# A change to a kernel

A Trainium2 kernel in raw Bass. Each change is traced through the code before it is run; then its result is given, and at the end why.

## The kernel

This version passes the check below. Parts that the changes do not touch are left out, as marked.

~~~python
import concourse.bass as bass
from concourse import mybir
from contextlib import ExitStack
F32 = mybir.dt.float32
I32 = mybir.dt.int32
BF16 = mybir.dt.bfloat16
F16 = mybir.dt.float16
ALU = mybir.AluOpType
ACT = mybir.ActivationFunctionType
AXX = mybir.AxisListType.X
ds = bass.ds
SP = mybir.EngineType.SP
DVE = mybir.EngineType.DVE
POOL = mybir.EngineType.Pool
def build(nc, x, src, dst, W1, b1, W2, b2, ln1_g, ln1_b, ln2_g, ln2_b, ei_w1, ei_b1, ei_w2, ei_b2,
          eu_w1, eu_b1, eu_w2, eu_b2, lne_g, lne_b, ew_w, ew_b, L1_W, L1_b, out):
    P = 128
    N, D = x.shape
    E = src.shape[0]
    NT = -(-N // P)
    NPAD = NT * P
# ... lines 22 to 24 left out
    GE = SUB * P
    U = 4
    G = -(-E // (GE * U)) * U
    STEPS = G // U
    EPAD = G * GE
    GP = STEPS
    WIN = 32
    MAXR = N // WIN + 1
    NALL = NPAD + WIN
# ... lines 34 to 37 left out
    CW = 11
    CGE = 2 * P
    CG = 26
    CB = -(-E // (CGE * CG))
    CMAXR = N // CW + 1
    CT = 25
    CELLS = NT * CW
    CN = CG * CW
    QG = G * GE // CGE
# ... lines 47 to 51 left out
    K = G * SUB
    CREDIT = 4
    LN_EPS = 1e-5
    def done(i):
        return i + 1 + CREDIT
    ctx = ExitStack()
    with ctx:
        sb = lambda n, s, d=F32: ctx.enter_context(nc.sbuf_tensor(n, s, d))
        sem = lambda n: ctx.enter_context(nc.semaphore(n))
        dram = lambda n, s, d=F32: nc.dram_tensor(n, s, d, kind="Internal").ap()
        rel_d = dram("rel_d", (EPAD,))
        span_d = dram("span_d", (G,), I32)
        base_d = dram("base_d", (G,), I32)
        deg_d = dram("deg_d", (2, NPAD))
        srcp_d = dram("srcp_d", (EPAD,), BF16)
        kept_d = dram("kept_d", (G, P, SUB * D))
# ... lines 68 to 73 stand in the diff
        tab_pr = dram("tab_pr", (NPAD, PR + D))
        tab_qs = dram("tab_qs", (NALL, PR))
        counts_sb = sb("counts", [P, NT * CN])
        x_sb = counts_sb[:, 0:NT * D].rearrange("p (t d) -> p t d", d=D)
# ... lines 78 to 83 stand in the diff
        assert 2 * U * SUB * (ED + D) <= NT * D and 2 * U * SUB * (PR + D) <= 2 * NT * D and WE <= P
        rows_kept = area[:, 0:2 * U * SUB * D].rearrange("p (s u e) -> p s u e", s=2, u=U)
# ... lines 86 to 101 left out
        pieces = sb("pieces", [P, 3 * NT * D // 2 + 2 * 2 * (P + CELLS + 1) // 2])
        h3 = pieces[:, 0:3 * NT * D // 2].bitcast(BF16).rearrange("p (k t d) -> p k t d", k=3, d=D)
# ... lines 104 to 125 left out
        srct = sb("srct", [P, K])
        iota_t = sb("iota_t", [P, HT])
        neg_p = sb("neg_p", [P, 1])
        s_off = sb("s_off", [P, 1])
# ... lines 130 to 135 stand in the diff
        tmpb = sb("tmpb", [P, K])
        idx = sb("idx", [P, 2, U * SUB], I32)
        o_idx = 3 * NT * D // 2 - K
        idx_all = pieces[:, o_idx:o_idx + K].bitcast(I32)
# ... lines 140 to 158 left out
        base_sb = sb("base_sb", [1, QG], I32)
        cell_ids = sb("cell_ids", [P, CELLS + 1], F16)
        part_ids = sb("part_ids", [P, P], BF16)
        staged_sums = sb("staged_sums", [P, 2, CN])
# ... lines 163 to 203 left out
        pb = lambda n: ctx.enter_context(nc.psum_tensor(n, [P, 512], F32))
        pt = [pb("pt0"), pb("pt1")]
        pu = [pb("pu0"), pb("pu1")]
        pz = [pb("pz0"), pb("pz1")]
        pd = [pb("pd0"), pb("pd1")]
        s_load = sem("loaded")
        s_store = sem("stored")
        s_pool = sem("pool_step")
        s_dve = sem("dve_step")
# ... lines 213 to 217 left out
        s_hotT = sem("hotT_ready")
        s_hot = sem("hot_ready")
        s_t = sem("t_done")
        s_relu = sem("t_relu_done")
        s_u = sem("u_done")
        s_urelu = sem("u_relu_done")
        s_z = sem("z_done")
        s_zcp = sem("z_copied")
        s_sum = sem("sum_done")
        s_acc = sem("acc_added")
        s_stage = sem("tile_staged")
        s_keep = [[sem(f"rows_kept{s}_{u}") for u in range(U)] for s in range(2)]
        s_sq = sem("distance_squared")
# ... lines 231 to 234 left out
        s_sig = sem("weights_made")
        s_sqrt = sem("root_done")
        s_kept = sem("weights_kept")
        s_hit = sem("one_hots_ready")
        s_built = sem("counts_built")
        s_count = sem("counts_copied")
        s_prod = sem("counts_times_rows")
        s_staged = sem("sums_staged")
# ... lines 243 to 263 left out
        s_cols = sem("index_columns_copied")
# ... lines 265 to 271 left out
        s_cast2 = sem("second_piece_made")
# ... lines 273 to 279 stand in the diff
        s_scaled2 = sem("x_scales")
        s_norm2 = sem("x_normalized")
        all_sems = [s_load, s_store, s_pool, s_dve, s_act, s_pe, s_idx, *sum(s_gat, []), *sum(s_win, []), s_hotT, s_hot, s_t,
                    s_relu, s_u, s_urelu, s_z, s_zcp, s_sum, s_acc, s_stage, s_sig, s_sqrt, s_kept,
                    *sum(s_keep, []), s_sq, s_oh, s_look, s_pick, s_w, s_hit, s_built, s_count, s_prod, s_staged, s_fold, s_pads, s_dsts, s_srcs, *s_x,
# ... lines 285 to 291 stand in the diff
            nc.gpsimd.sem_clear(range(all_sems[0].num, all_sems[0].num + len(all_sems)))
            nc.all_engine_barrier()
        def chain(eng, sm):
            n = [0]
            def link(ins):
                n[0] += 1
                ins.then_inc(sm, 1)
                eng.wait_ge(sm, n[0])
            return link
        GROW = U * GE
        FILL = 4
        SLOTS = U * SUB
        NF = SLOTS // FILL
# ... lines 305 to 317 left out
        ROUND = 1.5 * 2.0 ** 23
        gdst_i = acc[0:GP, 0:GROW].bitcast(I32)
        grel_q = acc[0:GP, 0:GROW]
        gdst = acc[0:GP, GROW:2 * GROW]
# ... lines 322 to 335 left out
        cell_cols = rawz
# ... lines 337 to 358 left out
        with nc.Block() as block:
# ... lines 360 to 380 left out
            def _(sp):
# ... lines 382 to 395 left out
                sp.dma_start(tab_q[NPAD:NALL, :], zeros[:, 0:ED]).then_inc(s_store, 16)
                sp.dma_start(tab_qs[NPAD:NALL, :], zeros[:, 0:PR]).then_inc(s_store, 16)
# ... lines 398 to 404 stand in the diff
                sp.wait_ge(s_span, 32)
                sp.dma_start(span_row, span_d.rearrange("(o g) -> o g", o=1)).then_inc(s_load, 16)
                sp.dma_start(base_sb[:, :], cspan_d.rearrange("(o g) -> o g", o=1)).then_inc(s_load, 16)
                rows_of = lambda d_: d_.rearrange("(p t) f -> p t f", t=NT)
                for k, (a, b) in enumerate(PIECES):
                    sp.wait_ge(s_norm, LAST_OF[k])
                    sp.dma_start(rows_of(tab_p)[:, a:b, ED:ED + D], h_sb[:, a:b, :]).then_inc(s_store, 16)
                    sp.wait_ge(s_tab, LAST_OF[k])
                    sp.dma_start(rows_of(tab_p)[:, a:b, 0:ED], big[:, a:b, 0:ED]).then_inc(s_store, 16)
                    sp.dma_start(rows_of(tab_q[0:NPAD, :])[:, a:b, :], big[:, a:b, ED:2 * ED]).then_inc(s_store, 16)
                sp.wait_ge(s_srcq, 7)
# ... lines 416 to 422 stand in the diff
                    act.dma_start(d_, s_).then_inc(s_weights, 16)
                load(w_pq[:, 0:ED], ei_w1[0:D, :])
# ... lines 425 to 529 left out
            def _(dve):
# ... lines 531 to 647 left out
                nc.vector.tensor_copy(wz[:, :], pd[1][:, 160:160 + ED + 1])
# ... lines 649 to 654 stand in the diff
                link(nc.vector.tensor_scalar(rounds_sb[:, 1:2], rounds_sb[:, 0:1], 5, None, ALU.arith_shift_right))
# ... lines 656 to 662 left out
                link(nc.vector.tensor_copy(rounds_sb[:, 3:4], top))
# ... lines 664 to 670 stand in the diff
                    sp.dma_start(base_sb[:, 0:G], base_d.rearrange("(o g) -> o g", o=1)).then_inc(s_load, 16)
                    sp.wait_ge(s_load, 16)
                @block.vector
                def _(dve):
                    nc.vector.tensor_copy(iota_row[:, :], iota_row0[:, :])
                    nc.vector.tensor_copy(iota_col[:, :], iota_col0[:, :])
# ... lines 677 to 684 stand in the diff
            link(nc.vector.tensor_scalar(iota_col[:, :], iota_col[:, :], float(WIN), None, ALU.add))
            link(nc.vector.tensor_scalar(base_sb[:, 0:G], base_sb[:, 0:G], WIN, NPAD, ALU.add, ALU.min))
# ... lines 687 to 711 left out
        def bases_of(eng, it):
            return nc.values_load_multi_w_load_instructions(
                base_sb[0:1, ds(it * U, U)], engines=(eng,), min_val=0, max_val=NALL - WIN)[1]
# ... lines 715 to 720 stand in the diff
            with nc.Block() as block:
                @block.sync
                def _(sp):
                    def windows_of(it, par, k, u, firsts):
                        i = it * U + u
                        sp.dma_start(rel_row[:, par, u, :],
                                     rel_d[ds(i * GE, GE)].rearrange("(o e) -> o e", o=1)
                                     .broadcast_to([WIN, GE])).then_inc(s_win[par][u], 16)
                        sp.dma_start(win[ED:WE, par, u, 0:width], wtab[ds(firsts[u], WIN), :]
                                     ).then_inc(s_win[par][u], 16)
                    def first_windows(it, par):
# ... lines 732 to 746 stand in the diff
                    with sp.Fori(0, (STEPS - 3) // 2) as q:
# ... lines 748 to 750 left out
                    for u in range(U):
                        keep_rows(sp, rows, STEPS - 2, 1, STEPS // 2 - 1, u, width)
# ... lines 753 to 759 stand in the diff
                @block.gpsimd
                def _(pool):
                    gather_rows(pool, rows, gtab, width + D, used)
                @block.vector
                def _(dve):
# ... lines 765 to 794 left out
                    def link(it, k, ins):
                        ins.then_inc(s_dve, 1)
                        dve.wait_ge(s_dve, it * LINKS + k)
# ... lines 798 to 814 left out
                    def hot_of(it):
                        dve.wait_ge(s_sum, done(it * U - 1))
                        nc.vector.tensor_tensor(
# ... lines 818 to 830 stand in the diff
                                                ALU.add).then_inc(s_acc, 1)
                    def step(it, par, k, behind, last):
                        if behind > 1:
                            keep_weights(it - 2)
                            firsts = bases_of(DVE, it - 2)
                        for u in range(U):
                            if update and not (last and u >= U - 2):
                                if u + 2 < U:
                                    hotT_of(it, par, k, u + 2)
# ... lines 840 to 845 stand in the diff
                                hot_of(it - 1)
                            if behind > 0 and update and u == 1:
# ... lines 848 to 854 stand in the diff
# ... lines 855 to 866 left out
                    for it in (STEPS - 2, STEPS - 1):
                        keep_weights(it)
                        firsts = bases_of(DVE, it)
# ... lines 870 to 874 left out
                def _(pe):
# ... lines 876 to 923 left out
                    def q_of(it, par, k, u):
                        i = it * U + u
                        pe.wait_ge(s_hotT, done(i))
                        pe.wait_ge(s_zcp, done(i - 2))
                        pe.wait_ge(s_gat[par][u], 16 * SUB * (k + 1))
                        pe.nop(nofuse=True)
                        for j in range(SUB):
# ... lines 931 to 940 stand in the diff
# ... lines 941 to 947 left out
# ... lines 948 to 954 stand in the diff
                        u_of(0, 0, 0)
                    step(0, 0, 0, True, False)
                    with pe.Fori(0, (STEPS - 3) // 2) as q:
                        step(2 * q + 1, 1, q, False, False)
# ... lines 959 to 969 stand in the diff
                        apart = uT[ED:WE, u % 2, :]
                        act.wait_ge(s_win[par][u], 32 * (k + 1))
                        act.wait_ge(s_hotT, done(i - 2))
                        nc.scalar.activation(apart, rel_row[:, par, u, :], ACT.Square, bias=iota_col[ED:WE, 0:1],
                                             scale=-1.0).then_inc(s_sq, 1)
# ... lines 975 to 991 left out
                    def relus(it, u):
# ... lines 993 to 998 left out
                        nc.scalar.activation(uT[:, u % 2, :], pu[u % 2][:, :], ACT.Relu,
                                             bias=eub1[:, 0:1]).then_inc(s_urelu, 1)
                    def next_indices(it, par, k):
                        for u in range(U):
                            act.wait_ge(s_gat[par][u], 16 * SUB * k)
# ... lines 1004 to 1013 stand in the diff
# ... lines 1014 to 1028 left out
                    with act.Fori(0, (STEPS - 3) // 2) as q:
                        step(2 * q + 1, 1, q, False)
# ... lines 1031 to 1036 stand in the diff
            end_stage()
            with nc.Block() as block:
                @block.vector
                def _(dve):
                    link = chain(dve, s_dve)
                    link(nc.vector.tensor_scalar(tmpb[:, :], rel[:, :], iota_row[:, 0:1], None, ALU.is_ge))
                    link(nc.vector.scalar_tensor_tensor(tmpb[:, :], rel[:, :], iota_row[:, WIN - 1:WIN], tmpb[:, :],
                                                        ALU.is_le, ALU.mult))
                    link(nc.vector.tensor_tensor(tmpb[:, :], tmpb[:, :], rawz[:, :], ALU.mult))
                    link(nc.vector.tensor_tensor(ew[:, :], ew[:, :], tmpb[:, :], ALU.add))
                    next_windows(dve, link)
            end_stage()
        def sum_kept_round(x_again=False):
# ... lines 1050 to 1065 left out
            with nc.Block() as block:
# ... lines 1067 to 1212 left out
                def _(pool):
# ... lines 1214 to 1216 left out
                    def step(it, par, k, before, left):
                        pool.wait_ge(s_staged, done(it))
                        firsts = bases_of(POOL, it)
# ... lines 1220 to 1227 left out
            with nc.Block() as block:
                @block.vector
                def _(dve):
# ... lines 1231 to 1237 stand in the diff
            with nc.Block() as block:
# ... lines 1239 to 1261 left out
                    def build(i, g):
                        pe.wait_ge(s_hit, done(i))
                        pe.wait_ge(s_count, done(i - 2))
                        for k, (t0, t1) in enumerate(halves):
                            for j in range(2):
                                last = nc.tensor.matmul(built[g % 2][k][:, 0:(t1 - t0) * CW], hit_p[:, g % 2, j, :],
                                                        hit_c[:, g % 2, j, t0 * CW:t1 * CW],
                                                        start=(j == 0), stop=(j == 1))
                        last.then_inc(s_built, 1)
# ... lines 1271 to 1280 left out
                    def batch(b, par, before):
                        for g in range(CG):
                            build(b * CG + g, g)
                            if before:
                                product(b - 1, 1 - par, g * NT // CG, (g + 1) * NT // CG)
# ... lines 1286 to 1293 left out
                def _(act):
# ... lines 1295 to 1304 left out
                    def stage_sums(b, par):
                        act.wait_ge(s_prod, done(b))
                        act.wait_ge(s_acc, done((b - 2) * CG + CG - 1 + CG))
                        nc.scalar.activation(staged_sums[:, par, :], pz[par][:, 0:CN], ACT.Copy).then_inc(s_staged, 1)
                    def batch(b, par, before):
                        act.wait_ge(s_prod, done(b - 2))
                        for g in range(CG):
                            take(b * CG + g, g, par)
                        if before:
                            stage_sums(b - 1, 1 - par)
# ... lines 1315 to 1319 left out
                    batch(CB - 1, 0, True)
# ... lines 1321 to 1349 stand in the diff
        def bc_rows(k, n):
# ... lines 1351 to 1427 left out
        def finish_first():
# ... lines 1429 to 1431 left out
            with nc.Block() as block:
                @block.gpsimd
                def _(pool):
                    for c in range(NC):
                        fetch_acc(pool, c, staged_)
# ... lines 1437 to 1535 left out
                def _(sp):
                    rows_of = lambda d_: d_.rearrange("(p t) f -> p t f", t=NT)
                    for k, (a, b) in enumerate(PIECES):
                        sp.wait_ge(s_aff, 2 * LAST_OF[k])
                        sp.dma_start(rows_of(tab_pr)[:, a:b, PR:PR + D], h_sb[:, a:b, :]).then_inc(s_store, 16)
                        sp.wait_ge(s_tab, LAST_OF[k])
                        sp.wait_ge(s_tab2, min(LAST_OF[k], NC - 1))
                        sp.dma_start(rows_of(tab_pr)[:, a:b, ED:PR], both[:, a:b, 0:D]).then_inc(s_store, 16)
                        sp.dma_start(rows_of(tab_qs[0:NPAD, :])[:, a:b, ED:PR], both[:, a:b, D:2 * D]).then_inc(s_store, 16)
                    sp.wait_ge(s_store, 16 * 3 * len(PIECES))
# ... lines 1546 to 1552 stand in the diff
                    def shift_x(c):
                        a, n = CHUNKS[c]
                        nc.gpsimd.tensor_tensor(x_sb[:, a:a + n, :], x_sb[:, a:a + n, :], bc_rows(5, n), ALU.add).then_inc(s_xb, 1)
                    def rest_of(c):
                        a, n = CHUNKS[c]
                        pool.wait_ge(s_cast, c + 1)
                        if c >= 2:
# ... lines 1560 to 1578 stand in the diff
                        rest_of(c)
# ... lines 1580 to 1600 left out
                def _(dve):
                    def affine(c):
# ... lines 1603 to 1609 left out
                        lane_statistics(dve, c, s_aff, 2, x_sb, lanes, s_stats2)
# ... lines 1611 to 1617 stand in the diff
                        a, n = CHUNKS[c]
                        dve.wait_ge(s_proj, c + 1)
# ... lines 1620 to 1627 stand in the diff
                        if c >= 1:
# ... lines 1629 to 1660 left out
                def _(act):
# ... lines 1662 to 1672 left out
                    def rows_of_last(c):
# ... lines 1674 to 1678 left out
                        last.then_inc(s_norm2, 1)
                        act.wait_ge(s_norm2, c + 1)
                        nc.scalar.activation(h3[:, 0, a:a + n, :], h_sb[:, a:a + n, :], ACT.Copy).then_inc(s_cast, 1)
# ... lines 1682 to 1688 stand in the diff
                        gelu(act, c)
# ... lines 1690 to 1707 left out
                    for c in range(HALF, NC + 1):
                        if c < NC:
                            rows_of_last(c)
                        if c > HALF:
                            copy_turned(act, c - 1, turned_)
# ... lines 1713 to 1725 stand in the diff
            norms, scales_ = s1, s2
            with nc.Block() as block:
                @block.gpsimd
                def _(pool):
                    for c in range(NC):
                        fetch_acc(pool, c, staged_)
                @block.tensor
                def _(pe):
                    for c in range(NC):
                        multiply_acc(pe, c, staged_, l1b[:, :])
# ... lines 1736 to 1800 left out
                def _(sp):
                    for k, (a, b) in enumerate(PIECES):
                        sp.dma_start(x_sb[:, a:b, :], x_d.rearrange("(p t) d -> p t d", t=NT)[:, a:b, :]).then_inc(s_x[k], 16)
                    for k, (a, b) in enumerate(PIECES):
                        sp.wait_ge(s_tab, LAST_OF[k])
                        x_parts(sp, out, a, b, s_store, False)
                    sp.wait_ge(s_store, sum(X_PARTS))
        def transpose_project(source, weight=None, width=D, into=None, add=False, to_acc=False):
# ... lines 1809 to 1815 left out
            with nc.Block() as block:
# ... lines 1817 to 1828 left out
                    def product(b, par, n):
                        if not to_acc:
                            pe.wait_ge(s_dve, done(b))
                            pe.wait_ge(s_act, done(b - 2))
                            for k in range(n):
                                last = nc.tensor.matmul(pu[par][:, k * P:k * P + width],
                                                        turned[:, par, k * P:(k + 1) * P], weight,
                                                        start=True, stop=True)
                            last.then_inc(s_u, 1)
# ... lines 1838 to 1868 left out
                def _(act):
# ... lines 1870 to 1894 left out
# ... lines 1895 to 1905 stand in the diff
                    for h in range(2):
                        sp.dma_start(dinv_h[h * HP:(h + 1) * HP, :],
                                     deg_d[0, :].rearrange("(p t) -> p t", t=HT)).then_inc(s_load, 16)
                    sp.wait_ge(s_load, 64)
# ... lines 1910 to 1925 left out
                def _(act):
                    act.wait_ge(s_load, 64)
# ... lines 1928 to 1950 stand in the diff
# ... lines 1951 to 1968 left out
~~~

## The check

Each version is built for the chip and then run in the instruction-level simulator with its race detector on. The run must end, and the outputs must be finite and agree with the reference within bounds. A version can fail by a data race, a semaphore race, a deadlock, NaN or inf, wrong values, a read of memory that it has not written, or a refusal by the build. The simulator fills memory that was never written with NaN and refuses most reads of bytes that still belong to an earlier tile.

## Change 1, to the kernel above

~~~diff
--- before.py
+++ after.py
@@ -68,6 +68,9 @@
         cbase_d = dram("cbase_d", (QG,), I32)
         cspan_d = dram("cspan_d", (QG,), I32)
         cell_d = dram("cell_d", (P, K))
+        pos_d = dram("pos_d", (P, K))
+        part_d = dram("part_d", (P, K))
+        counts_d = dram("counts_d", (QG, P, CELLS), BF16)
         x_d = dram("x_d", (NPAD, D))
         tab_p = dram("tab_p", (NPAD, ED + D))
         tab_q = dram("tab_q", (NALL, ED))
@@ -78,6 +81,9 @@
         h_sb = sb("h_sb", [P, NT, D])
         area = counts_sb[:, NT * D:2 * NT * D]
         counts = counts_sb[:, :].bitcast(BF16).rearrange("p (b t n) -> p b t n", b=2, t=NT)
+        counts_in = counts_sb[:, :].bitcast(BF16).rearrange("p (b g c) -> p b g c", b=2, g=CG)
+        HG = 2 * GE // CGE
+        staged_counts = area[:, 0:2 * U // 2 * HG * CELLS // 2].bitcast(BF16).rearrange("p (s g c) -> p s g c", s=U, g=HG)
         big = area[:, :].rearrange("p (t d) -> p t d", d=D)
         rows_first = counts_sb[:, 0:2 * U * SUB * (ED + D)].rearrange("p (s u j f) -> p s u j f", s=2, u=U, j=SUB)
         rows_again = counts_sb[:, 0:2 * U * SUB * (PR + D)].rearrange("p (s u j f) -> p s u j f", s=2, u=U, j=SUB)
@@ -130,6 +136,16 @@
         wd = sb("wd", [P, U * SUB])
         wr = sb("wr", [P, U * SUB])
         acc = sb("acc", [P, NALL])
+        deg_first = pieces[0:2, 0:NALL]
+        deg_again = acc[0:2, 0:NALL]
+        cell_codes = acc[:, 0:K]
+        src_parts = acc[:, K:2 * K]
+        src_cells = acc[:, 2 * K:3 * K]
+        o3 = 3 * K
+        hit_p0 = acc[:, o3:o3 + 2 * P].bitcast(BF16).rearrange("p (s j n) -> p s j n", s=2, j=2)
+        o3 += 2 * P
+        hit_c0 = acc[:, o3:o3 + 2 * (CELLS + 1)].bitcast(BF16).rearrange("p (s j n) -> p s j n", s=2, j=2)
+        assert o3 + 2 * (CELLS + 1) <= NPAD
         rel = sb("rel", [P, K])
         ew = sb("ew", [P, K])
         rawz = sb("rawz", [P, K])
@@ -273,7 +289,9 @@
         s_rest = sem("rest_made")
         s_split = sem("third_piece_made")
         s_code = sem("codes_made")
-        s_upper = sem("upper_half_marked")
+        s_reld = sem("relative_dst_stored")
+        s_cstore = [sem(f"counts_stored{s}") for s in range(U)]
+        s_cin = [sem(f"counts_in{s}") for s in range(2)]
         s_stats2 = sem("x_statistics")
         s_var2 = sem("x_variance")
         s_sqrt2 = sem("x_roots")
@@ -285,7 +303,7 @@
                     s_weights, s_consts, s_bias, s_rel, s_relq, s_srcq, s_span, s_stats, s_var, s_scaled, s_norm, s_turn,
                     s_turned, s_proj, s_tab, s_col, s_cols,
                     s_aggr, s_aggs, s_gelu, s_aff, s_tab2, s_xb, s_cast, s_cast2, s_rest,
-                    s_split, s_code, s_upper, s_stats2, s_var2, s_sqrt2, s_scaled2, s_norm2]
+                    s_split, s_code, s_reld, *s_cstore, *s_cin, s_stats2, s_var2, s_sqrt2, s_scaled2, s_norm2]
         assert sorted(s.num for s in all_sems) == list(range(all_sems[0].num, all_sems[0].num + len(all_sems)))
         def end_stage():
             nc.gpsimd.dma_reset()
@@ -398,7 +416,7 @@
                 sp.wait_ge(s_rel, 6 + U)
                 sp.dma_start(base_d.rearrange("(p u) -> p u", p=GP), gint[:, 0:U]).then_inc(s_store, 16)
                 sp.dma_start(span_d.rearrange("(p u) -> p u", p=GP), gint[:, U:2 * U]).then_inc(s_span, 16)
-                sp.dma_start(rel_d.rearrange("(p e) -> p e", p=GP), gdst).then_inc(s_store, 16)
+                sp.dma_start(rel_d.rearrange("(p e) -> p e", p=GP), gdst).then_inc(s_reld, 16)
                 sp.wait_ge(s_relq, 6 + QS)
                 sp.dma_start(cbase_d.rearrange("(p q) -> p q", p=GP), cint[:, 0:QS]).then_inc(s_store, 16)
                 sp.dma_start(cspan_d.rearrange("(p q) -> p q", p=GP), cint[:, QS:2 * QS]).then_inc(s_span, 16)
@@ -416,7 +434,7 @@
                 sp.dma_start(srcp_d.rearrange("(p e) -> p e", p=GP), gsrcp).then_inc(s_store, 16)
                 sp.wait_ge(s_cols, 4 * NF)
                 sp.dma_start(cell_d, cell_cols[:, :]).then_inc(s_store, 16)
-                sp.wait_ge(s_store, 16 * (4 + 1 + 12 + 2))
+                sp.wait_ge(s_store, 16 * (4 + 12 + 2))
             @block.scalar
             def _(act):
                 def load(d_, s_):
@@ -649,6 +667,19 @@
                 nc.vector.tensor_copy(wv[:, ED:ED + 1], pd[1][:, 136:137])
                 nc.vector.tensor_scalar(hsgw[:, :], pd[1][:, 140:141], 0.5, None, ALU.mult)
                 nc.vector.tensor_tensor(eub1[:, :], eub1[:, :], pd[1][:, 144:145], ALU.add)
+                code_link = chain(dve, s_code)
+                dve.wait_ge(s_cols, 4 * NF)
+                dve.wait_ge(s_reld, 16)
+                upper = acc[:, 3 * K:3 * K + K // 2].bitcast(BF16)
+                nc.vector.tensor_tensor(src_parts, idx_all, srct[:, :], ALU.subtract)
+                nc.vector.tensor_scalar(src_cells, srct[:, :], float(CW), 1.0, ALU.mult, ALU.add)
+                code_link(nc.vector.tensor_scalar(upper, srct[:, :], float(NT), None, ALU.is_ge))
+                nc.vector.tensor_scalar(src_parts, src_parts, 1.0 / NT, ROUND, ALU.mult, ALU.add)
+                code_link(nc.vector.scalar_tensor_tensor(src_cells, upper, -float(NT * CW), src_cells, ALU.mult, ALU.add))
+                nc.vector.scalar_tensor_tensor(src_parts, src_parts, ROUND, upper, ALU.subtract, ALU.add)
+                code_link(nc.vector.tensor_tensor(cell_codes, src_cells, cell_cols[:, :], ALU.add))
+                code_link(nc.vector.scalar_tensor_tensor(cell_codes, cell_cols[:, :], float(CW - 1), cell_codes,
+                                                         ALU.is_le, ALU.mult))
                 dve.wait_ge(s_load, 32)
                 link = chain(dve, s_pe)
                 link(nc.vector.tensor_reduce(rounds_sb[:, 0:1], span_row, axis=AXX, op=ALU.max))
@@ -664,7 +695,7 @@
         end_stage()
         rounds = nc.values_load(rounds_sb[0:1, 2:3], min_val=1, max_val=MAXR)
         count_rounds = nc.values_load(rounds_sb[0:1, 3:4], min_val=1, max_val=CMAXR)
-        def reset_windows(clear_weights=False, clear_rows=0):
+        def reset_windows(clear_weights=False, clear=None):
             with nc.Block() as block:
                 @block.sync
                 def _(sp):
@@ -677,8 +708,8 @@
                     nc.vector.memset(s_off[:, :], 0.0)
                     if clear_weights:
                         nc.vector.memset(ew[:, :], 0.0)
-                    if clear_rows:
-                        nc.vector.memset(acc[0:clear_rows, 0:NPAD], 0.0)
+                    if clear is not None:
+                        nc.vector.memset(clear, 0.0)
             end_stage()
         def next_windows(dve, link):
             link(nc.vector.tensor_scalar(iota_row[:, :], iota_row[:, :], float(WIN), None, ALU.add))
@@ -715,6 +746,9 @@
         def edge_round(update):
             width = PR if update else ED
             rows = rows_again if update else rows_first
+            degree_sums = deg_again if update else deg_first
+            built = [[pt[0], pt[1]], [pu[0], pu[1]]]
+            halves = ((0, CT), (CT, NT))
             gtab, wtab = (tab_pr, tab_qs) if update else (tab_p, tab_q)
             used = s_u if update else s_t
             LINKS = 8
@@ -732,15 +766,27 @@
                         firsts = bases_of(SP, it)
                         for u in range(U):
                             windows_of(it, par, 0, u, firsts)
+                    def store_counts(it, par, half):
+                        q0 = (it * U + 2 * half) * 2
+                        sp.wait_ge(s_count, done(q0 + HG - 1))
+                        sp.dma_start(counts_d[ds(q0, HG), :, :].rearrange("g p c -> p g c"),
+                                     staged_counts[:, par * 2 + half, :, :]).then_inc(s_cstore[par * 2 + half], 16)
                     def step(it, par, k):
                         firsts = bases_of(SP, it + 1)
                         for u in range(U):
                             keep_rows(sp, rows, it - 1, 1 - par, k - 1 + par, u, width)
                             sp.wait_ge(used, done((it - 1) * U + u))
                             windows_of(it + 1, 1 - par, k + par, u, firsts)
+                            if not update and u % 2:
+                                store_counts(it - 1, 1 - par, u // 2)
+                    if not update:
+                        for s in range(U):
+                            sp.sem_inc(s_cstore[s], 16)
                     first_windows(0, 0)
                     first_windows(1, 1)
                     if not update:
+                        sp.dma_start(pos_d, src_cells).then_inc(s_store, 16)
+                        sp.dma_start(part_d, src_parts).then_inc(s_store, 16)
                         rows_of = lambda d_: d_.rearrange("(p t) f -> p t f", t=NT)
                         sp.dma_start(rows_of(tab_pr)[:, :, 0:ED], big[:, :, 0:ED]).then_inc(s_store, 16)
                         sp.dma_start(rows_of(tab_qs[0:NPAD, :])[:, :, 0:ED], big[:, :, ED:2 * ED]).then_inc(s_store, 16)
@@ -753,7 +799,13 @@
                     for u in range(U):
                         keep_rows(sp, rows, STEPS - 1, 0, STEPS // 2, u, width)
                     if not update:
-                        sp.wait_ge(s_store, 32)
+                        for half in range(2):
+                            store_counts(STEPS - 2, 1, half)
+                        for half in range(2):
+                            store_counts(STEPS - 1, 0, half)
+                        sp.wait_ge(s_store, 64)
+                        for s in range(U):
+                            sp.wait_ge(s_cstore[s], 16 * (STEPS // 2 + 2 - s // 2))
                     for u in range(U):
                         sp.wait_ge(s_keep[0][u], 16 * (STEPS // 2 + 1))
                         sp.wait_ge(s_keep[1][u], 16 * (STEPS // 2))
@@ -818,13 +870,23 @@
                             hot[:, :, :], iota_row[:, :].unsqueeze(2).broadcast_to([P, WIN, U * SUB]),
                             rel[:, ds(it * U * SUB, U * SUB)].unsqueeze(1).broadcast_to([P, WIN, U * SUB]),
                             ALU.is_equal).then_inc(s_hot, 1)
+                    def hits_of(it, u):
+                        for h in range(2):
+                            q = (it * U + u) * 2 + h
+                            dve.wait_ge(s_built, done(q - 2))
+                            for j in range(2):
+                                nc.vector.tensor_scalar(hit_p0[:, h, j, :], part_ids[:, :],
+                                                        src_parts[:, ds(q * 2 + j, 1)], None, ALU.is_equal)
+                                last = nc.vector.tensor_scalar(hit_c0[:, h, j, :], cell_ids[:, :],
+                                                               cell_codes[:, ds(q * 2 + j, 1)], None, ALU.is_equal)
+                            last.then_inc(s_hit, 1)
                     def keep_weights(it):
                         dve.wait_ge(s_sig, done(it))
                         nc.vector.tensor_copy(rawz[:, ds(it * U * SUB, U * SUB)],
                                               wts[:, :, :, 0].rearrange("p u j -> p (u j)")).then_inc(s_kept, 1)
                     def add(it, u, first):
                         i = it * U + u
-                        a = acc[0:2, ds(first, WIN)]
+                        a = degree_sums[:, ds(first, WIN)]
                         dve.wait_ge(s_sum, done(it * U + U - 1))
                         dve.wait_ge(s_acc, done(i - 1))
                         nc.vector.tensor_tensor(a, a, pd[u % 2][0:2, u // 2 * WIN:(u // 2 + 1) * WIN],
@@ -840,6 +902,8 @@
                                 else:
                                     hotT_of(it + 1, 1 - par, k + par, u + 2 - U)
                             take_z(it, par, u)
+                            if not update:
+                                hits_of(it, u)
                             if behind > 1:
                                 add(it - 2, u, firsts[u])
                             if behind > 0 and u == 0:
@@ -848,7 +912,7 @@
                                 scale(it - 1)
                         if update:
                             variance(it)
-                    for s_ in (s_zcp, s_hot, s_kept, s_acc) + ((s_hotT,) if update else (s_t, s_relu)):
+                    for s_ in (s_zcp, s_hot, s_kept, s_acc) + ((s_hotT,) if update else (s_t, s_relu, s_hit)):
                         dve.sem_inc(s_, CREDIT)
                     if update:
                         for s in range(2):
@@ -931,10 +995,25 @@
                             last = nc.tensor.matmul(pz[u % 2][:, j * ED:(j + 1) * ED], tT[ED:WE, u, j * P:(j + 1) * P],
                                                     win[ED:WE, par, u, 0:ED], start=True, stop=True)
                         last.then_inc(s_z, 1)
+                    def build(it, u):
+                        for h in range(2):
+                            q = (it * U + u) * 2 + h
+                            pe.wait_ge(s_hit, done(q))
+                            pe.wait_ge(s_count, done(q - 2))
+                            for s, (t0, t1) in enumerate(halves):
+                                for j in range(2):
+                                    last = nc.tensor.matmul(built[h][s][:, 0:(t1 - t0) * CW], hit_p0[:, h, j, :],
+                                                            hit_c0[:, h, j, t0 * CW:t1 * CW],
+                                                            start=(j == 0), stop=(j == 1))
+                            last.then_inc(s_built, 1)
                     def step(it, par, k, first, last):
                         for u in range(U):
                             if not update:
                                 q_of(it, par, k, u)
+                                if u > 0:
+                                    build(it, u - 1)
+                                elif not first:
+                                    build(it - 1, U - 1)
                             elif u < U - 1:
                                 t_of(it, par, k, u + 1)
                                 z_of(it, u)
@@ -948,7 +1027,7 @@
                         if not first:
                             for u in range(U):
                                 degree_of(it - 1, u)
-                    for s_ in (s_z, s_sum) + ((s_t, s_u) if update else ()):
+                    for s_ in (s_z, s_sum) + ((s_t, s_u) if update else (s_built,)):
                         pe.sem_inc(s_, CREDIT)
                     if update:
                         t_of(0, 0, 0, 0)
@@ -959,11 +1038,13 @@
                         step(2 * q + 2, 0, q + 1, False, False)
                     step(STEPS - 2, 1, STEPS // 2 - 1, False, False)
                     step(STEPS - 1, 0, STEPS // 2, False, True)
+                    if not update:
+                        build(STEPS - 1, U - 1)
                     for u in range(U):
                         degree_of(STEPS - 1, u)
                 @block.scalar
                 def _(act):
-                    for s_ in (s_sig,) + ((s_relu, s_urelu) if update else (s_hotT, s_sq)):
+                    for s_ in (s_sig,) + ((s_relu, s_urelu) if update else (s_hotT, s_sq, s_count)):
                         act.sem_inc(s_, CREDIT)
                     def hotT_by_distance(it, par, k, u):
                         i = it * U + u
@@ -1004,10 +1085,28 @@
                         act.nop(nofuse=True)
                         nc.scalar.activation(idx[:, par, :], idx_all[:, ds(it * U * SUB, U * SUB)],
                                              ACT.Copy).then_inc(s_idx, 1)
+                    def take_counts(it, par, k, u):
+                        for h in range(2):
+                            act.wait_ge(s_built, done((it * U + u) * 2 + h))
+                            if u % 2 == 0 and h == 0:
+                                act.wait_ge(s_cstore[par * 2 + u // 2], 16 * (k + 1))
+                                act.nop(nofuse=True)
+                            for s, (t0, t1) in enumerate(halves):
+                                last = nc.scalar.activation(
+                                    staged_counts[:, par * 2 + u // 2, u % 2 * 2 + h, t0 * CW:t1 * CW],
+                                    built[h][s][:, 0:(t1 - t0) * CW], ACT.Copy)
+                            last.then_inc(s_count, 1)
                     def step(it, par, k, first, last=False):
                         if not (first or last):
                             next_indices(it + 1, 1 - par, k + par)
                         for u in range(U):
+                            if not update and u == U - 1:
+                                if first:
+                                    act.wait_ge(s_store, 64)
+                                    act.nop(nofuse=True)
+                                take_counts(it, par, k, 0)
+                            elif not update and not first:
+                                take_counts(it - 1, 1 - par, k - 1 + par, u + 1)
                             if not update and u + 2 < U:
                                 hotT_by_distance(it, par, k, u + 2)
                             elif not update and not last:
@@ -1031,6 +1130,9 @@
                         step(2 * q + 2, 0, q + 1, False)
                     step(STEPS - 2, 1, STEPS // 2 - 1, False)
                     step(STEPS - 1, 0, STEPS // 2, False, True)
+                    if not update:
+                        for u in range(1, U):
+                            take_counts(STEPS - 1, 0, STEPS // 2, u)
                     if update:
                         root_of(STEPS - 1)
                     weights_of(STEPS - 1)
@@ -1231,7 +1333,88 @@
                     nc.vector.tensor_scalar(s_off[:, :], s_off[:, :], float(SW), None, ALU.add)
                     nc.vector.tensor_scalar(base_sb[:, 0:G], base_sb[:, 0:G], SW, NPAD, ALU.add, ALU.min)
             end_stage()
+        def product_round():
+            with nc.Block() as block:
+                @block.sync
+                def _(sp):
+                    def load(b, par):
+                        sp.wait_ge(s_prod, done(b - 2))
+                        sp.dma_start(counts_in[:, par, :, :],
+                                     counts_d[ds(b * CG, CG), :, :].rearrange("g p c -> p g c")).then_inc(s_cin[par], 16)
+                    load(0, 0)
+                    load(1, 1)
+                    with sp.Fori(1, CB // 2) as q:
+                        load(2 * q, 0)
+                        load(2 * q + 1, 1)
+                    load(CB - 1, 0)
+                @block.vector
+                def _(dve):
+                    nc.vector.memset(s_off[:, :], 0.0)
+                @block.tensor
+                def _(pe):
+                    pe.sem_inc(s_prod, CREDIT)
+                    def product(b, par, k):
+                        pe.wait_ge(s_cin[par], 16 * (k + 1))
+                        pe.wait_ge(s_staged, done(b - 2))
+                        for t in range(NT):
+                            for r in range(3):
+                                last = nc.tensor.matmul(pz[par][:, 0:CN].rearrange("p (g w) -> p g w", w=CW), h3[:, r, t, :],
+                                                        counts_in[:, par, :, t * CW:(t + 1) * CW],
+                                                        start=(t == 0 and r == 0), stop=(t == NT - 1 and r == 2))
+                        last.then_inc(s_prod, 1)
+                    with pe.Fori(0, CB // 2) as q:
+                        product(2 * q, 0, q)
+                        product(2 * q + 1, 1, q)
+                    product(CB - 1, 0, CB // 2)
+                @block.scalar
+                def _(act):
+                    act.preload_act_table(ACT.Copy)
+                    act.sem_inc(s_staged, CREDIT)
+                    def stage_sums(b, par):
+                        act.wait_ge(s_prod, done(b))
+                        act.wait_ge(s_acc, done((b - 2) * CG + CG - 1 + CG))
+                        nc.scalar.activation(staged_sums[:, par, :], pz[par][:, 0:CN], ACT.Copy).then_inc(s_staged, 1)
+                    with act.Fori(0, CB // 2) as q:
+                        stage_sums(2 * q, 0)
+                        stage_sums(2 * q + 1, 1)
+                    stage_sums(CB - 1, 0)
+                @block.gpsimd
+                def _(pool):
+                    add_sums(pool)
+            end_stage()
+        def add_sums(pool):
+            pool.sem_inc(s_acc, CREDIT + CG)
+            def batch(b, par):
+                pool.wait_ge(s_staged, done(b))
+                for g0 in range(0, CG, U):
+                    n = min(U, CG - g0)
+                    firsts = nc.values_load_multi_w_load_instructions(
+                        base_sb[0:1, ds(b * CG + g0, n)], engines=(POOL,), min_val=0, max_val=NPAD)[1]
+                    for g in range(g0, g0 + n):
+                        a = acc[:, ds(firsts[g - g0], CW)]
+                        pool.wait_ge(s_acc, done(b * CG + g - 1 + CG))
+                        nc.gpsimd.tensor_tensor(a, a, staged_sums[:, par, g * CW:(g + 1) * CW],
+                                                ALU.add).then_inc(s_acc, 1)
+            with pool.Fori(0, CB // 2) as q:
+                batch(2 * q, 0)
+                batch(2 * q + 1, 1)
+            batch(CB - 1, 0)
         def count_round():
+            with nc.Block() as block:
+                @block.sync
+                def _(sp):
+                    sp.dma_start(rel[:, :], cell_d).then_inc(s_load, 16)
+                    sp.dma_start(srct[:, :], pos_d).then_inc(s_load, 16)
+                    sp.dma_start(ew[:, :], part_d).then_inc(s_load, 16)
+                    sp.wait_ge(s_load, 48)
+                @block.vector
+                def _(dve):
+                    link = chain(dve, s_dve)
+                    dve.wait_ge(s_load, 48)
+                    link(nc.vector.tensor_scalar(s_off[:, :], s_off[:, :], float(CW), None, ALU.add))
+                    link(nc.vector.tensor_scalar(rel[:, :], rel[:, :], s_off[:, 0:1], None, ALU.subtract))
+                    link(nc.vector.tensor_scalar(base_sb[:, :], base_sb[:, :], CW, NPAD, ALU.add, ALU.min))
+            end_stage()
             built = [[pt[0], pt[1]], [pu[0], pu[1]]]
             halves = ((0, CT), (CT, NT))
             code = tmpb
@@ -1321,29 +1504,7 @@
                     stage_sums(CB - 1, 0)
                 @block.gpsimd
                 def _(pool):
-                    pool.sem_inc(s_acc, CREDIT + CG)
-                    def batch(b, par):
-                        pool.wait_ge(s_staged, done(b))
-                        for g0 in range(0, CG, U):
-                            n = min(U, CG - g0)
-                            firsts = nc.values_load_multi_w_load_instructions(
-                                base_sb[0:1, ds(b * CG + g0, n)], engines=(POOL,), min_val=0, max_val=NPAD)[1]
-                            for g in range(g0, g0 + n):
-                                a = acc[:, ds(firsts[g - g0], CW)]
-                                pool.wait_ge(s_acc, done(b * CG + g - 1 + CG))
-                                nc.gpsimd.tensor_tensor(a, a, staged_sums[:, par, g * CW:(g + 1) * CW],
-                                                        ALU.add).then_inc(s_acc, 1)
-                    with pool.Fori(0, CB // 2) as q:
-                        batch(2 * q, 0)
-                        batch(2 * q + 1, 1)
-                    batch(CB - 1, 0)
-            end_stage()
-            with nc.Block() as block:
-                @block.vector
-                def _(dve):
-                    link = chain(dve, s_dve)
-                    link(nc.vector.tensor_scalar(rel[:, :], rel[:, :], float(CW), None, ALU.subtract))
-                    link(nc.vector.tensor_scalar(base_sb[:, :], base_sb[:, :], CW, NPAD, ALU.add, ALU.min))
+                    add_sums(pool)
             end_stage()
         def bc_t(v):
             return v[:, :].unsqueeze(2).broadcast_to([P, NT, D])
@@ -1546,7 +1707,6 @@
             end_stage()
         def finish_second():
             staged_, turned_, rest_, lanes, (mean_, gap_, var_, rstd_, shift_, *_) = room(area)
-            code = tmpb
             with nc.Block() as block:
                 @block.gpsimd
                 def _(pool):
@@ -1560,19 +1720,9 @@
                             pool.wait_ge(s_split, c - 1)
                         nc.gpsimd.tensor_tensor(tiles(rest_[:, c % 2, :], n), h_sb[:, a:a + n, :], h3[:, 0, a:a + n, :],
                                                 ALU.subtract).then_inc(s_rest, 1)
-                    def codes():
-                        link = chain(pool, s_code)
-                        pool.wait_ge(s_upper, 2)
-                        link(nc.gpsimd.tensor_scalar(ew[:, :], ew[:, :], 1.0 / NT, 0.25, ALU.mult, ALU.add))
-                        link(nc.gpsimd.tensor_scalar(ew[:, :], ew[:, :], ROUND, ROUND, ALU.add, ALU.subtract))
-                        link(nc.gpsimd.tensor_tensor(ew[:, :], ew[:, :], code[:, :], ALU.add))
-                        link(nc.gpsimd.tensor_scalar(code[:, :], code[:, :], -float(NT * CW), 1.0, ALU.mult, ALU.add))
-                        link(nc.gpsimd.tensor_scalar(srct[:, :], srct[:, :], float(CW), None, ALU.mult))
-                        link(nc.gpsimd.tensor_tensor(srct[:, :], srct[:, :], code[:, :], ALU.add))
                     for c in range(NC):
                         fetch_acc(pool, c, staged_)
                         shift_x(c)
-                    codes()
                     pool.wait_ge(s_stage, NC)
                     nc.gpsimd.memset(acc[:, :], 0.0)
                     for c in range(NC):
@@ -1611,7 +1761,6 @@
                     def split(c):
                         a, n = CHUNKS[c]
                         dve.wait_ge(s_cast2, c + 1)
-                        dve.wait_ge(s_upper, 2)
                         nc.vector.tensor_tensor(h3[:, 2, a:a + n, :], tiles(rest_[:, c % 2, :], n), h3[:, 1, a:a + n, :],
                                                 ALU.subtract).then_inc(s_split, 1)
                     def own_part(c):
@@ -1620,8 +1769,6 @@
                         dve.wait_ge(s_rest, c + 1)
                         nc.vector.tensor_tensor(h_sb[:, a:a + n, :], tiles(pz[c % 2], n), bc_rows(6, n),
                                                 ALU.add).then_inc(s_tab, 1)
-                    nc.vector.tensor_tensor(ew[:, :], idx_all, srct[:, :], ALU.subtract).then_inc(s_upper, 1)
-                    nc.vector.tensor_scalar(code[:, :], srct[:, :], float(NT), None, ALU.is_ge).then_inc(s_upper, 1)
                     for c in range(NC + 1):
                         if c < NC:
                             scale_aggregates(dve, c, 1)
@@ -1682,7 +1829,6 @@
                     def second_piece(c):
                         a, n = CHUNKS[c]
                         act.wait_ge(s_rest, c + 1)
-                        act.wait_ge(s_upper, 1)
                         nc.scalar.activation(h3[:, 1, a:a + n, :], tiles(rest_[:, c % 2, :], n), ACT.Copy).then_inc(s_cast2, 1)
                     act.preload_act_table(ACT.Gelu)
                     for c in range(NC):
@@ -1713,13 +1859,12 @@
                             second_piece(c - 1)
                 @block.sync
                 def _(sp):
-                    sp.dma_start(rel[:, :], cell_d).then_inc(s_load, 16)
                     sp.dma_start(base_sb[:, :], cbase_d.rearrange("(o g) -> o g", o=1)).then_inc(s_load, 16)
                     for k, (a, b) in enumerate(PIECES):
                         sp.wait_ge(s_aff, 2 * LAST_OF[k])
                         sp.dma_start(x_d.rearrange("(p t) d -> p t d", t=NT)[:, a:b, :], x_sb[:, a:b, :]).then_inc(s_store, 16)
                     sp.wait_ge(s_store, 16 * len(PIECES))
-                    sp.wait_ge(s_load, 32)
+                    sp.wait_ge(s_load, 16)
             end_stage()
         def finish_last():
             staged_ = room(pieces)[0]
@@ -1895,11 +2040,11 @@
                     for b, n in tails:
                         take(b, b % 2, n)
             end_stage()
-        def degrees():
+        def degrees(sums):
             with nc.Block() as block:
                 @block.sync
                 def _(sp):
-                    sp.dma_start(deg_d, acc[0:2, 0:NPAD]).then_inc(s_store, 16)
+                    sp.dma_start(deg_d, sums[:, 0:NPAD]).then_inc(s_store, 16)
                     sp.wait_ge(s_store, 16)
                     for r_, d_ in ((0, dinv), (1, cinv)):
                         sp.dma_start(d_[:, :], deg_d[r_, :].rearrange("(p t) -> p t", t=NT)).then_inc(s_load, 16)
@@ -1928,23 +2073,24 @@
                     nc.scalar.activation(dinv[:, :], dinv[:, :], ACT.Sqrt, bias=1.0).then_inc(s_act, 1)
                     nc.scalar.activation(dinv_h, dinv_h, ACT.Sqrt, bias=1.0).then_inc(s_act, 1)
             end_stage()
-        def aggregate(x_again=False):
-            degrees()
+        def aggregate(sums, x_again=False):
+            degrees(sums)
             transpose_project(big, to_acc=True)
             reset_windows()
             with nc.Fori(0, rounds):
                 sum_kept_round(x_again)
-        reset_windows(clear_weights=True, clear_rows=2)
+        reset_windows(clear_weights=True, clear=deg_first)
         with nc.Fori(0, rounds):
             edge_round(False)
-        aggregate()
+        aggregate(deg_first)
         finish_first()
-        reset_windows(clear_weights=True, clear_rows=2)
+        reset_windows(clear_weights=True, clear=deg_again)
         with nc.Fori(0, rounds):
             edge_round(True)
-        aggregate(x_again=True)
+        aggregate(deg_again, x_again=True)
         finish_second()
-        with nc.Fori(0, count_rounds):
+        product_round()
+        with nc.Fori(1, count_rounds):
             count_round()
         finish_last()
 _INS = ["x", "src", "dst", "L0_gnn_W1", "L0_gnn_b1", "L0_gnn_W2", "L0_gnn_b2", "L0_gnn_ln1_g", "L0_gnn_ln1_b",
~~~

### Trace

1. Hunks in order.
- DRAM: `pos_d`, `part_d`, `counts_d (QG,P,CELLS)`.
- `counts_in` aliases all of `counts_sb`. `staged_counts` aliases `area`.
- `deg_first` aliases `pieces[0:2]`. The codes and `hit_p0`, `hit_c0` alias `acc`.
- Semaphores: `s_upper` out; `s_reld`, four `s_cstore`, two `s_cin` in.
- Prologue: the `rel_d` store moves to `s_reld`, and DVE makes the codes.
- `reset_windows` clears a given view.
- `edge_round(False)` builds, stages and stores counts, using `pt`, `pu`, `s_hit`, `s_built`, `s_count`.
- `product_round` and `add_sums` are new. `count_round` reloads its columns.
- `finish_second` loses the code work. `degrees(sums)` takes its source. The count loop starts at 1.

2. Sizes. The product fills all of `pz[par][:, 0:CN]` from stationary `h3[:, r, t, :]`, so D = 128. `big` holds 2*ED columns, so ED = 64. The assert `2*U*SUB*(ED+D) <= NT*D` and HG = 4 (SUB = 4) give NT >= 48. CT = 25 gives NT <= 50. Take 49: CELLS = 539. `staged_counts` takes 4*4*539/2 = 4312 words of the 6272 in `area`. `rows_first` takes 6144 of the lower 6272. No overlap. `counts_in` holds 2*26*539 = 28028 bf16 = 14014 words, which is exactly NT*CN.

3. Does `deg_first` hit `idx_all`? It takes about 6304 words. `idx_all` starts at 9408-K. The new assert 3K+256+1080 <= 6272 gives K <= 1645, so it starts at 7763 or later. Clear.

4. Code arithmetic. `srct` runs below 2*NT (it is tested against NT), so `idx_all - srct` is a multiple of 2*NT. Scaling by 1/NT and adding ROUND rounds to the integer without the old 0.25. Subtracting ROUND and adding `upper` gives the partition. `src_cells` = t*CW+1, as the removed lines gave. `cell_codes` runs 0..539, exact in F16. Each dependent DVE read lies behind a `code_link` on the producer or on a later op of that in-order engine.

5. Are `acc` bytes still being read when the codes overwrite them? `gdst` is, by the `rel_d` store; `dve.wait_ge(s_reld, 16)` covers it. The `grel_q` columns are behind `s_cols`. Where `gsrcp` lives is in left-out lines; no printed line puts it in `acc`. The store count is 4+12+2 = 18 after one move, which agrees.

6. Credits. `s_hit` (DVE), `s_built` (PE) and `s_count` (ACT) each get 4. PE waits done(q) on `s_hit`, 5 at q=0. `s_count` done(-2) = 3 passes. `hit_p0[h]` is rewritten after `s_built` done(q-2), and bank pair `built[h]` after `s_count` done(q-2). Non-update work shows only `pz` and `pd` in use (`q_of`, `add`), and `s_u` is waited only with update. `pt` and `pu` are free there as far as printed.

7. Can the four engines lock up? With i = it*4+u, PE runs q_of(i) then build(i-1). DVE runs take_z(i) then hits(i). ACT takes counts of i-3 and then makes hotT(i+2). build(i-1) needs take(i-2), at ACT unit i+1. DVE reaches take_z(i) after hits(i-1), which needs build(i-2), which needs take(i-3), the opening of ACT unit i. As far as these waits go, ACT may wait inside unit i for take_z(i). First trip: build(1) waits for take(0) at ACT u=3; ACT gets there because q_of(0) precedes build(1). Last trip: PE's extra `build(STEPS-1, U-1)` needs take(u=1) and take(u=2), which ACT does before `weights_of(STEPS-1)`. The place of `weights_of(it-1)` inside ACT's step is left out. If it stood after u=0 and waited on DVE work behind hits(it,0), it would need take(it-1,2) at u=1. The call after the last step suits an end-of-step place, but no line settles it.

8. SP. store_counts(it-1,0) at step it, u=1 waits for take(it-1,1), ACT step it, u=0. That ACT point needs windows of step `it`, issued in SP step it-1. Half 1 waits for ACT u=2, whose later hotT needs window (it+1,0), already issued at SP u=0. No cycle.

9. `s_cstore` values, STEPS = 2m+1. Slots 0 and 1: 16 by sem_inc plus m+1 stores = 16(m+2), against `16*(STEPS//2+2-s//2)` = 16(m+2). Slots 2 and 3: 16(m+1), equal. A take with k=0 passes at 16; k=1 needs 32, the first store complete. A slot's next store is issued only after the take that waited for the previous one, so no two share the count in flight. take(it-1, 1-par, k-1+par): it=1 gives par 0, k=0; it=2, k=1 gives par 1, k=0; it=2m-1, k=m-1 gives par 0, k=m-1. All right.

10. Does staging overwrite `big` while it is being stored to `tab_pr` and `tab_qs`? In a round, `act.wait_ge(s_store, 64)` covers four DMAs: two table stores, `pos_d`, `part_d`. The first take follows. But the loop runs `rounds` times: a second trip would store staged counts as table rows and give wrong values in update. That needs a group span of 32 or more nodes in 512 edges. K <= 1645 means at most about 210k edges over about 6200 nodes; if E is near that, 512 edges cover about 16 nodes, so one round is likely for such a graph. The inputs are not printed, so this is only a possible fault.

11. Does `aggregate` need `big` from before? In the second pass `rows_again` covers 32*(192+128) = 10240 words, past 6272 and so over `area`. `big` must already be remade between the edge round and `transpose_project`. Overwriting it in the first pass is equally harmless. The codes in `acc` end below NPAD, and `to_acc` rewrites that part.

12. `product_round`. load(0) and load(1) wait 3 and 4 against 4 credits. load(2) waits for product 0. PE waits 16*(k+1) on `s_cin[par]`, one DMA in flight per buffer. ACT's `s_acc` waits are 4 at b=0 and 30 at b=1, against 30 credited. Pool's first wait is done(25) = 30. The final batch CB-1 has par 0 and k = CB//2. `counts_d` has 8*STEPS = QG rows, all stored with all CELLS. `x_sb` beneath is in `x_d`, and `finish_last` reloads it. Operand 26x11 bf16 gives 286 columns, one bank.

13. `count_round` after the first. `s_off` is zeroed in `product_round`, then gains 11; `rel` is reloaded and has `s_off` taken off; `base_sb` gains 11. Consistent. If `count_rounds` is 1, no trip of `Fori(1, count_rounds)` is needed. If the builder's loop ran once it would add only window-1 edges, none of which would exist, so the values would stand.

14. `finish_second`. The waits on `s_upper` guarded `idx_all` against h3's second and third pieces; its reader is gone, so they may go. The load count drops to 16 with one DMA. `part_ids` and `cell_ids` are now read in the first edge round; they are own tensors whose writers are left out.

15. Weighing. No printed line yields a certain fault. Remaining risks are more than one round, the hidden ACT order, and hidden writers of the id rows. The riskiest new access is `staged_counts` over `big`, closed within a round by `act.wait_ge(s_store, 64)`. The forecast is a pass.

Verdict before the run: it passes the check (chance of passing: 77 in 100).

### Result

The version passed the check. It also gave the right result on a Trainium2 chip.

## Why change 1 passed

A near version failed with a data race:

~~~text
RaceCondition: Single-core race (core 0)
WRITE(acc) without proper synchronization with prior op READ(acc) that updates stored to 64, but this WRITE only waited on stored >= 0. The prior op is SDMA packets on HWDGE queue of SP (qSPDynamicHW) engines 0 (#33 on engine 0).
Prior Instruction I-109 :  SP DMACopy out=[dt.float32@rel_d_set:[[2048, 101], [1, 2048]]] in=[dt.float32@acc_set+2048:[[6304, 101], [1, 2048]]] queue=qSPDynamicHW mode=Copy oob_is_err=True cce_op=AluOpType.bypass single_packet=False ant_dge_precooked=True  update:S[stored]+=16
[cut]
~~~

From that version to this one:

~~~diff
--- before.py
+++ after.py
@@ -290,4 +290,5 @@
         s_split = sem("third_piece_made")
         s_code = sem("codes_made")
+        s_reld = sem("relative_dst_stored")
         s_cstore = [sem(f"counts_stored{s}") for s in range(U)]
         s_cin = [sem(f"counts_in{s}") for s in range(2)]
@@ -303,5 +304,5 @@
                     s_turned, s_proj, s_tab, s_col, s_cols,
                     s_aggr, s_aggs, s_gelu, s_aff, s_tab2, s_xb, s_cast, s_cast2, s_rest,
-                    s_split, s_code, *s_cstore, *s_cin, s_stats2, s_var2, s_sqrt2, s_scaled2, s_norm2]
+                    s_split, s_code, s_reld, *s_cstore, *s_cin, s_stats2, s_var2, s_sqrt2, s_scaled2, s_norm2]
         assert sorted(s.num for s in all_sems) == list(range(all_sems[0].num, all_sems[0].num + len(all_sems)))
         def end_stage():
@@ -416,5 +417,5 @@
                 sp.dma_start(base_d.rearrange("(p u) -> p u", p=GP), gint[:, 0:U]).then_inc(s_store, 16)
                 sp.dma_start(span_d.rearrange("(p u) -> p u", p=GP), gint[:, U:2 * U]).then_inc(s_span, 16)
-                sp.dma_start(rel_d.rearrange("(p e) -> p e", p=GP), gdst).then_inc(s_store, 16)
+                sp.dma_start(rel_d.rearrange("(p e) -> p e", p=GP), gdst).then_inc(s_reld, 16)
                 sp.wait_ge(s_relq, 6 + QS)
                 sp.dma_start(cbase_d.rearrange("(p q) -> p q", p=GP), cint[:, 0:QS]).then_inc(s_store, 16)
@@ -434,5 +435,5 @@
                 sp.wait_ge(s_cols, 4 * NF)
                 sp.dma_start(cell_d, cell_cols[:, :]).then_inc(s_store, 16)
-                sp.wait_ge(s_store, 16 * (4 + 1 + 12 + 2))
+                sp.wait_ge(s_store, 16 * (4 + 12 + 2))
             @block.scalar
             def _(act):
@@ -669,11 +670,12 @@
                 code_link = chain(dve, s_code)
                 dve.wait_ge(s_cols, 4 * NF)
-                upper = tmpb
+                dve.wait_ge(s_reld, 16)
+                upper = acc[:, 3 * K:3 * K + K // 2].bitcast(BF16)
                 nc.vector.tensor_tensor(src_parts, idx_all, srct[:, :], ALU.subtract)
                 nc.vector.tensor_scalar(src_cells, srct[:, :], float(CW), 1.0, ALU.mult, ALU.add)
-                code_link(nc.vector.tensor_scalar(upper[:, :], srct[:, :], float(NT), None, ALU.is_ge))
+                code_link(nc.vector.tensor_scalar(upper, srct[:, :], float(NT), None, ALU.is_ge))
                 nc.vector.tensor_scalar(src_parts, src_parts, 1.0 / NT, ROUND, ALU.mult, ALU.add)
-                code_link(nc.vector.scalar_tensor_tensor(src_cells, upper[:, :], -float(NT * CW), src_cells, ALU.mult, ALU.add))
-                nc.vector.scalar_tensor_tensor(src_parts, src_parts, ROUND, upper[:, :], ALU.subtract, ALU.add)
+                code_link(nc.vector.scalar_tensor_tensor(src_cells, upper, -float(NT * CW), src_cells, ALU.mult, ALU.add))
+                nc.vector.scalar_tensor_tensor(src_parts, src_parts, ROUND, upper, ALU.subtract, ALU.add)
                 code_link(nc.vector.tensor_tensor(cell_codes, src_cells, cell_cols[:, :], ALU.add))
                 code_link(nc.vector.scalar_tensor_tensor(cell_codes, cell_cols[:, :], float(CW - 1), cell_codes,
~~~

The easiest place to break is the new writing into `acc` during the prologue. The near version's message reads `acc_set+2048`, 101 rows of 2048, into `rel_d_set`: that is `gdst`, columns 2048 to 4096. It gives GROW = 2048 and 101 steps; with U = 4 and the trace's SUB = 4, G = 404 and K = 1616. So `src_parts` takes columns 1616 to 3232 and `src_cells` 3232 to 4848, and both overlap `gdst`.

The near version waited only on `s_cols`, and the message says the write "only waited on stored >= 0". The write is likely the first subtraction into `src_parts`, since the message does not name it.

The rule comes from the DMA skill page: DMA completion is known only from the full semaphore increment. `s_store` is shared with other transfers. Here the store increments its own `s_reld`, and `dve.wait_ge(s_reld, 16)` stands before the first write. The final `s_store` count falls from 19 to 18 transfers to match. The same change moved `upper` off `tmpb`; the message says nothing of that.

The staging over `big` holds within one round by `act.wait_ge(s_store, 64)`.

The trace in hindsight. Step 5 decided it, with the right wait, though without the overlapping columns.

Step 14 is false where it says the `s_upper` waits "guarded `idx_all` against h3's second and third pieces": with K = 1616, `idx_all` is words 7792 to 9408, inside the third piece (6272 to 9408); the second is 3136 to 6272.

Steps 5 (`s_cols` over `grel_q`, place of `gsrcp`), 7 (`weights_of`), 11 (`big` remade) and 14 (id rows) rested on left-out lines; the pass settles them for this input. Step 2 is false where it says "CT = 25 gives NT <= 50": `halves` puts NT-25 tiles of 11 columns in the second bank, so one 512-column bank allows NT up to 71; its value 49 is right, since the message's row of 6304 is NPAD+32 with NPAD = 49*128. Step 10's possible fault stands in the passing version: a second round would store staged counts as table rows. More than one round is not run as far as printed.

To carry over. When new scratch is laid over a buffer that an earlier DMA still reads, compute both column ranges and order the first write behind that DMA's completion, as here by a wait on its own full increment; a wait on another engine's progress does not cover it unless that progress is itself ordered behind that DMA's completion.
